# A change to a kernel

A Trainium2 kernel in Tile for eight cores. Each change is traced through the code before it is run; then its result is given, and at the end why.

## The inputs

From the reference program:

~~~python
kernel_name = 'mk_flamingo_gated_d1_seqx_r8_82ab09'
~~~

The reference program's inputs, by name, type and shape, before any split over the cores:

~~~text
x: bfloat16 [8, 128, 256]
ctx_2048: bfloat16 [8, 128, 256]
g_xattn: bfloat16 [1]
g_ffn: bfloat16 [1]
L0_xattn_Wq: bfloat16 [128, 128]
L0_xattn_bq: bfloat16 [128]
L0_xattn_Wk: bfloat16 [128, 128]
L0_xattn_bk: bfloat16 [128]
L0_xattn_Wv: bfloat16 [128, 128]
L0_xattn_bv: bfloat16 [128]
L0_xattn_Wo: bfloat16 [128, 128]
L0_xattn_bo: bfloat16 [128]
L0_ffn_w_router: bfloat16 [256, 32]
L0_ffn_corr_bias: bfloat16 [32]
L0_ffn_gate_w: bfloat16 [32, 256, 176]
L0_ffn_up_w: bfloat16 [32, 256, 176]
L0_ffn_down_w: bfloat16 [32, 176, 256]
L0_ffn_sh_gate_w: bfloat16 [256, 352]
L0_ffn_sh_up_w: bfloat16 [256, 352]
L0_ffn_sh_down_w: bfloat16 [352, 256]
~~~

## The kernel

This version passes the check below.

~~~python
import numpy as np
from concourse import bass, mybir
from concourse.libnrt import (
    PhysicalAddress,
    get_dma_mask_from_physical,
    logical_to_physical_core_id,
)
from concourse.masks import make_identity
BF = mybir.dt.bfloat16
F32 = mybir.dt.float32
F16 = mybir.dt.float16
I32 = mybir.dt.int32
ACT = mybir.ActivationFunctionType
ALU = mybir.AluOpType
AX = mybir.AxisListType
ET = mybir.EngineType
PE, POOL = ET.PE, ET.Pool
B, C, T = 8, 128, 256
NH, KC = 16, 8
SCALE = 1.0 / np.sqrt(KC)
E, M = 32, 176
NG, EG = 4, 8
NJ = EG * M // 128
EPS = 1e-5
def input_shard_spec():
    core = ("core_a", "core_b", "hbm")
    return {"x": (core, None, None), "ctx_2048": (core, None, None)}
def softmax_true_max(tc, nc, rot, psb, ident, hbf, q, kk, va, o_f):
    with tc.For_i(0, NH) as h:
        qm = rot.tile([128, T], F16, name="qm")
        nc.vector.tensor_scalar(
            out=qm[:], in0=q[:], scalar1=hbf[:, bass.ds(h, 1)], scalar2=None, op0=ALU.mult
        )
        for tt in range(2):
            f_ps = psb.tile([128, T], F32, name="f_ps", tag="b")
            nc.tensor.matmul(f_ps[:], qm[:, tt * 128 : (tt + 1) * 128], kk[:], start=True, stop=True)
            nm = rot.tile([128, 1], F32, name="nm")
            nc.vector.reduce_max(out=nm[:], in_=f_ps[:], axis=AX.X)
            nc.vector.tensor_scalar(out=nm[:], in0=nm[:], scalar1=-float(SCALE), scalar2=None, op0=ALU.mult)
            fp = rot.tile([128, T], BF, name="fp")
            nc.scalar.activation(fp[:], f_ps[:], ACT.Exp, scale=float(SCALE), bias=nm[:])
            ft_ps = psb.tile([128, 2, 128], BF, name="ft_ps", tag="b")
            ft = rot.tile([128, 2, 128], BF, name="ft")
            for s in range(2):
                nc.tensor.transpose(ft_ps[:, s, :], fp[:, s * 128 : (s + 1) * 128], ident[:])
            nc.vector.tensor_copy(out=ft[:], in_=ft_ps[:])
            vh = rot.tile([128, 2, KC + 1], F16, name="vh")
            nc.vector.tensor_copy(out=vh[:, :, None, :], in_=va[:, :, bass.ds(h, 1), :])
            po = psb.tile([128, KC + 1], F32, name="po", tag="b")
            for s in range(2):
                nc.tensor.matmul(po[:], ft[:, s, :], vh[:, s, :], start=(s == 0), stop=(s == 1))
            nc.vector.tensor_copy(out=o_f[:, tt, bass.ds(h, 1), :], in_=po[:, None, :])
def kernel(tc, ins, outs):
    nc = tc.nc
    out = outs[0]
    A = "L0_xattn_"
    F = "L0_ffn_"
    with (
        nc.allow_non_contiguous_dma("bias columns"),
        tc.sbuf_pool(name="const", bufs=1) as const,
        tc.sbuf_pool(name="wts", bufs=1) as wts,
        tc.sbuf_pool(name="work", bufs=1) as work,
        tc.sbuf_pool(name="rot", bufs=6) as rot,
        tc.psum_pool(name="psb", bufs=5) as psb,
        tc.psum_pool(name="psm", bufs=1) as psm,
        tc.psum_pool(name="psx", bufs=1) as psx,
        tc.manual_schedule(engines={ET.PE, ET.Activation, ET.DVE, ET.Pool, ET.SP}),
    ):
        nc.scalar.preload_act_table_set("natural_log_exp_and_others")
        x_sb = work.tile([128, T], BF, name="x_sb")
        c_sb = work.tile([128, T], BF, name="c_sb")
        w4 = work.tile([128, 4, 128], BF, name="w4")
        bcol = work.tile([128, 4], BF, name="bcol")
        gts = work.tile([128, 2], BF, name="gts")
        cb_b = work.tile([128, E], BF, name="cb_b")
        wr_b = work.tile([128, 2, E], BF, name="wr_b")
        shg = wts.tile([128, 2, 352], BF, name="shg")
        shu = wts.tile([128, 2, 352], BF, name="shu")
        shd = wts.tile([128, 3, 256], BF, name="shd")
        gs_, us_, gw, uw, dw = [], [], [], [], []
        for g in range(NG):
            gs_.append(wts.tile([128, EG, 2, M], BF, name=f"gs{g}"))
            us_.append(wts.tile([128, EG, 2, M], BF, name=f"us{g}"))
            gw.append(wts.tile([128, 2, EG, M], BF, name=f"gw{g}"))
            uw.append(wts.tile([128, 2, EG, M], BF, name=f"uw{g}"))
            dw.append(wts.tile([128, NJ, 256], BF, name=f"dw{g}"))
        def load_gu(stage, g, nm):
            es = slice(g * EG, (g + 1) * EG)
            nc.sync.dma_start(out=stage[g][:], in_=ins[F + nm][es].rearrange("e (p k) m -> p e k m", k=2))
        def load_d(g):
            es = slice(g * EG, (g + 1) * EG)
            nc.sync.dma_start(
                out=dw[g][:],
                in_=ins[F + "down_w"][es].rearrange("e m h -> (e m) h").rearrange("(p j) h -> p j h", j=NJ),
            )
        nc.sync.dma_start(out=x_sb[:], in_=ins["x"][0])
        nc.sync.dma_start(out=w4[:, 0, :], in_=ins[A + "Wk"][:, :])
        nc.sync.dma_start(out=w4[:, 1, :], in_=ins[A + "Wq"][:, :])
        nc.sync.dma_start(out=c_sb[:], in_=ins["ctx_2048"][0])
        nc.sync.dma_start(out=w4[:, 2, :], in_=ins[A + "Wv"][:, :])
        load_gu(gs_, 0, "gate_w")
        nc.sync.dma_start(out=w4[:, 3, :], in_=ins[A + "Wo"][:, :])
        nc.sync.dma_start(out=wr_b[:], in_=ins[F + "w_router"].rearrange("(p k) e -> p k e", k=2))
        nc.sync.dma_start(out=cb_b[:], in_=ins[F + "corr_bias"][None, :].to_broadcast((128, E)))
        nc.sync.dma_start(out=bcol[:, 2:3], in_=ins[A + "bv"][:, None])
        nc.sync.dma_start(out=bcol[:, 3:4], in_=ins[A + "bo"][:, None])
        load_gu(us_, 0, "up_w")
        nc.sync.dma_start(out=shg[:], in_=ins[F + "sh_gate_w"].rearrange("(p k) m -> p k m", k=2))
        nc.sync.dma_start(out=shu[:], in_=ins[F + "sh_up_w"].rearrange("(p k) m -> p k m", k=2))
        nc.sync.dma_start(
            out=shd[:, 0:2, :], in_=ins[F + "sh_down_w"][0:256].rearrange("(a p) h -> p a h", a=2)
        )
        nc.sync.dma_start(out=shd[:96, 2, :], in_=ins[F + "sh_down_w"][256:352])
        for g in range(1, NG):
            load_gu(gs_, g, "gate_w")
            load_gu(us_, g, "up_w")
            load_d(g - 1)
        load_d(NG - 1)
        nc.gpsimd.dma_start(out=bcol[:, 0:1], in_=ins[A + "bk"][:, None])
        nc.gpsimd.dma_start(out=bcol[:, 1:2], in_=ins[A + "bq"][:, None])
        ident = const.tile([128, 128], BF, name="ident")
        make_identity(nc, ident[:])
        nc.gpsimd.dma_start(out=gts[:, 0:1], in_=ins["g_xattn"][None, :].to_broadcast((128, 1)))
        nc.gpsimd.dma_start(out=gts[:, 1:2], in_=ins["g_ffn"][None, :].to_broadcast((128, 1)))
        every = work.tile([128, B, T], BF, name="every")
        nc.gpsimd.memset(every[:], 0.0)
        for g in range(NG):
            nc.gpsimd.tensor_copy(out=gw[g][:].rearrange("p k e m -> p e k m"), in_=gs_[g][:])
            nc.gpsimd.tensor_copy(out=uw[g][:].rearrange("p k e m -> p e k m"), in_=us_[g][:])
        eps_c = const.tile([128, 1], F32, name="eps_c")
        nc.vector.memset(eps_c[:], EPS)
        va = work.tile([128, 2, NH, KC + 1], F16, name="va")
        nc.vector.memset(va[:], 1.0)
        safe = work.tile([NH, 2], BF, name="safe")
        nc.vector.memset(safe[:], 1.0)
        def ln_scale(st, nm):
            mv = work.tile([128, 2], F32, name=nm + "mv")
            rs = work.tile([128, 1], F32, name=nm + "rs")
            nc.vector.bn_aggr(out=mv[:], in_=st)
            nc.scalar.activation(rs[:], mv[:, 1:2], ACT.Ln, bias=eps_c[:])
            nc.scalar.activation(rs[:], rs[:], ACT.Exp, scale=-0.5)
            return mv, rs
        st1 = work.tile([128, 6], F32, name="st1")
        nc.vector.bn_stats(out=st1[:], in_=x_sb[:])
        mv1, rs1 = ln_scale(st1[:], "l1")
        wT = work.tile([128, 4, 128], BF, name="wT")
        mask = const.tile([128, 4], F32, name="mask")
        nc.vector.reduce_sum(
            out=mask[:], in_=ident[:].rearrange("p (i j r) -> p j i r", i=4, j=4, r=8), axis=AX.XY
        )
        def w_transpose(i, pool, tag):
            w_ps = pool.tile([128, 128], BF, name="w_ps", tag=tag)
            nc.tensor.transpose(w_ps[:], w4[:, i, :], ident[:])
            nc.vector.tensor_copy(out=wT[:, i, :], in_=w_ps[:])
        H2 = [slice(0, 128), slice(128, 256)]
        w_transpose(0, psb, "b")
        w_transpose(1, psb, "b")
        bkq = work.tile([128, 2], F32, name="bkq")
        nc.vector.tensor_copy(out=bkq[:], in_=bcol[:, 0:2])
        xn = work.tile([128, T], F16, name="xn")
        kk = work.tile([128, T], F16, name="kk")
        q = work.tile([128, T], F16, name="q")
        k_ps = [psb.tile([128, 128], F32, name=f"k_ps{s}", tag="b") for s in range(2)]
        q_ps = [psb.tile([128, 128], F32, name=f"q_ps{s}", tag="b") for s in range(2)]
        nc.tensor.matmul(k_ps[0][:], wT[:, 0, :], c_sb[:, H2[0]], start=True, stop=True)
        for s in range(2):
            nc.vector.tensor_scalar(
                out=xn[:, H2[s]], in0=x_sb[:, H2[s]], scalar1=mv1[:, 0:1], scalar2=rs1[:],
                op0=ALU.subtract, op1=ALU.mult,
            )
            nc.tensor.matmul(q_ps[s][:], wT[:, 1, :], xn[:, H2[s]], start=True, stop=True)
            if s == 0:
                nc.tensor.matmul(k_ps[1][:], wT[:, 0, :], c_sb[:, H2[1]], start=True, stop=True)
        for s in range(2):
            nc.scalar.activation(kk[:, H2[s]], k_ps[s][:], ACT.Identity, bias=bkq[:, 0:1])
            nc.scalar.activation(q[:, H2[s]], q_ps[s][:], ACT.Identity, bias=bkq[:, 1:2])
        km = work.tile([128, 4, T], F16, name="km")
        for s in range(2):
            for j in range(4):
                nc.vector.tensor_scalar(
                    out=km[:, j, H2[s]], in0=kk[:, H2[s]], scalar1=mask[:, j : j + 1], scalar2=None, op0=ALU.mult
                )
        pT = work.tile([128, 2, 2, NH, 128], BF, name="pT")
        def scores(tt, s, i):
            sc = psb.tile([128, 4, 128], F32, name="sc", tag="b")
            for j in range(4):
                nc.tensor.matmul(
                    sc[:, j, :], km[32 * i : 32 * i + 32, j, H2[s]], q[32 * i : 32 * i + 32, H2[tt]],
                    start=True, stop=True,
                )
            nc.scalar.activation(pT[:, tt, s, 4 * i : 4 * i + 4, :], sc[:], ACT.Exp, scale=float(SCALE))
        def pv(o_ps, tt, i):
            for h in range(4 * i, 4 * i + 4):
                for s in range(2):
                    nc.tensor.matmul(
                        o_ps[:, h, :], pT[:, tt, s, h, :], va[:, s, h, :], start=(s == 0), stop=(s == 1)
                    )
        for i in range(4):
            scores(0, 0, i)
        sq = work.tile([128, 2, T], BF, name="sq")
        nc.vector.tensor_tensor(out=sq[:, 0, :], in0=q[:], in1=q[:], op=ALU.mult)
        w_transpose(2, psb, "b")
        nc.vector.tensor_tensor(out=sq[:, 1, :], in0=kk[:], in1=kk[:], op=ALU.mult)
        v_ps = psm.tile([128, 2, 128], F32, name="v_ps", tag="m")
        for s in range(2):
            nc.tensor.matmul(v_ps[:, s, :], c_sb[:, H2[s]], wT[:, 2, :], start=True, stop=True)
        hb = const.tile([128, NH], BF, name="hb")
        nc.vector.reduce_max(out=hb[:], in_=ident[:].rearrange("p (h r) -> p h r", r=KC), axis=AX.X)
        hbf = const.tile([128, NH], F32, name="hbf")
        nc.vector.tensor_copy(out=hbf[:], in_=hb[:])
        for s in range(2):
            nc.vector.tensor_copy(out=va[:, s, :, 0:KC], in_=v_ps[:, s, :].rearrange("p (h k) -> p h k", h=NH))
        tg = const.tile([128, 2], F32, name="tg")
        for i in range(4):
            scores(0, 1, i)
        nc.scalar.activation(tg[:], gts[:], ACT.Exp, scale=2.0)
        w_transpose(3, psb, "b")
        scores(1, 0, 0)
        x2_ps = [psx.tile([128, 128], F32, name="x2_ps0", tag="x0"), None]
        o_ps0 = psx.tile([128, NH, KC + 1], F32, name="o_ps0", tag="x1")
        st2 = work.tile([128, 2, 6], F32, name="st2")
        oT = [work.tile([128, 128], F16, name=f"oT{tt}") for tt in range(2)]
        def residual(tt):
            nc.tensor.matmul(x2_ps[tt][:], ident[:], x_sb[:, H2[tt]], start=True, stop=False)
        def normalize(tt, o, pool, tag):
            rec = work.tile([128, NH], F32, name="rec")
            nc.vector.reciprocal(out=rec[:], in_=o[:, :, KC])
            o_sb = work.tile([128, NH, KC], F16, name="o_sb")
            nc.vector.scalar_tensor_tensor(
                out=o_sb[:], in0=o[:, :, 0:KC], scalar=tg[:, 0:1],
                in1=rec[:, :, None].to_broadcast((128, NH, KC)), op0=ALU.mult, op1=ALU.mult,
            )
            if tt == 1:
                bn2(0)
            oT_ps = pool.tile([128, 128], F16, name="oT_ps", tag=tag)
            nc.tensor.transpose(oT_ps[:], o_sb[:].rearrange("p h k -> p (h k)"), identh[:])
            nc.vector.tensor_copy(out=oT[tt][:], in_=oT_ps[:])
        def project(tt):
            nc.tensor.matmul(x2_ps[tt][:], wT[:, 3, :], oT[tt][:], start=False, stop=True)
        def bn2(tt):
            nc.vector.bn_stats(out=st2[:, tt, :], in_=x2_ps[tt][:])
        n_ps = psm.tile([NH, 2, T], F32, name="n_ps", tag="m")
        nc.tensor.matmul(n_ps[:], hb[:], sq[:], start=True, stop=True)
        nmax = work.tile([NH, 2], F32, name="nmax")
        nc.vector.reduce_max(out=nmax[:], in_=n_ps[:], axis=AX.X)
        nc.vector.tensor_scalar(
            out=safe[:, 0:1], in0=nmax[:, 0:1], scalar1=nmax[:, 1:2], scalar2=float((60.0 / SCALE) ** 2),
            op0=ALU.mult, op1=ALU.is_le,
        )
        identh = const.tile([128, 128], F16, name="identh")
        nc.vector.tensor_copy(out=identh[:], in_=ident[:])
        scores(1, 0, 1)
        scores(1, 0, 2)
        nc.vector.tensor_scalar(out=tg[:], in0=tg[:], scalar1=1.0, scalar2=None, op0=ALU.add)
        nc.vector.reciprocal(out=tg[:], in_=tg[:])
        nc.vector.tensor_scalar(out=tg[:], in0=tg[:], scalar1=-2.0, scalar2=1.0, op0=ALU.mult, op1=ALU.add)
        for i in range(2):
            pv(o_ps0, 0, i)
        scores(1, 0, 3)
        scores(1, 1, 0)
        c_ps = psm.tile([1, 1], F32, name="c_ps", tag="m")
        nc.tensor.matmul(c_ps[:], safe[:, 0:1], safe[:, 1:2], start=True, stop=True)
        safe_i = work.tile([1, 1], I32, name="safe_i")
        nc.vector.tensor_copy(out=safe_i[:], in_=c_ps[:])
        scores(1, 1, 1)
        scores(1, 1, 2)
        for i in range(2, 4):
            pv(o_ps0, 0, i)
        scores(1, 1, 3)
        residual(0)
        o_ps1 = psm.tile([128, NH, KC + 1], F32, name="o_ps1", tag="m")
        pv(o_ps1, 1, 0)
        normalize(0, o_ps0[:], psb, "b")
        pv(o_ps1, 1, 1)
        cnt = nc.values_load(safe_i[0:1, 0:1], min_val=0, max_val=16)
        for i in range(2, 4):
            pv(o_ps1, 1, i)
        with tc.If(cnt < 16, preferred_fallthrough_block=False):
            o_f = work.tile([128, 2, NH, KC + 1], F32, name="o_f")
            softmax_true_max(tc, nc, rot, psb, ident, hbf, q, kk, va, o_f)
            nc.vector.tensor_copy(out=o_ps1[:], in_=o_f[:, 1])
            normalize(0, o_f[:, 0], psb, "b")
        project(0)
        x2_ps[1] = psx.tile([128, 128], F32, name="x2_ps1", tag="x1")
        residual(1)
        normalize(1, o_ps1[:], psb, "b")
        project(1)
        bn2(1)
        def keep_busy(n, width):
            for _ in range(n):
                nc.tensor.matmul(
                    busy[:, :width], gw[0][:, 0].rearrange("p e m -> p (e m)")[:, 0:128],
                    gs_[0][:].rearrange("p e k m -> p (e k m)")[:, 0:width], start=True, stop=True,
                )
        busy = psb.tile([128, 512], F32, name="busy", tag="b")
        keep_busy(2, 512)
        bo_ps = psm.tile([128, 1], F32, name="bo_ps", tag="m")
        nc.tensor.matmul(bo_ps[:], wT[:, 3, :], bcol[:, 2:3], start=True, stop=True)
        keep_busy(1, 512)
        keep_busy(1, 352)
        mv2, rs2 = ln_scale(st2[:], "l2")
        warm = work.tile([128, 1], F32, name="warm")
        nc.scalar.activation(warm[:], rs2[:], ACT.Silu)
        x2c = work.tile([128, T], F16, name="x2c")
        for tt in range(2):
            nc.vector.tensor_scalar(
                out=x2c[:, H2[tt]], in0=x2_ps[tt][:], scalar1=mv2[:, 0:1], scalar2=None, op0=ALU.subtract
            )
        diag = work.tile([128, 128], F16, name="diag")
        nc.vector.tensor_scalar(out=diag[:], in0=identh[:], scalar1=rs2[:], scalar2=None, op0=ALU.mult)
        boe = work.tile([128, 1], F32, name="boe")
        nc.vector.tensor_scalar(out=boe[:], in0=bo_ps[:], scalar1=bcol[:, 3:4], scalar2=None, op0=ALU.add)
        boe2 = work.tile([128, 1], F32, name="boe2")
        nc.vector.tensor_tensor(out=boe2[:], in0=boe[:], in1=tg[:, 0:1], op=ALU.mult)
        htg = const.tile([128, 1], F32, name="htg")
        nc.vector.tensor_scalar(out=htg[:], in0=tg[:, 1:2], scalar1=0.5, scalar2=None, op0=ALU.mult)
        cbp = work.tile([128, E], F32, name="cbp")
        nc.vector.tensor_scalar(out=cbp[:], in0=cb_b[:], scalar1=0.5, scalar2=None, op0=ALU.add)
        xT_ps = [psb.tile([128, 128], F32, name=f"xT_ps{k}", tag="b") for k in range(2)]
        xT = work.tile([128, 2, 128], F16, name="xT")
        for k in range(2):
            nc.tensor.matmul(
                xT_ps[k][:], x2c[:].rearrange("p (h k) -> p k h", k=2)[:, k, :], diag[:], start=True, stop=True
            )
        y_ps = [psx.tile([128, 128], F32, name=f"y_ps{tt}", tag=f"x{tt}") for tt in range(2)]
        for tt in range(2):
            nc.tensor.matmul(y_ps[tt][:], ident[:], x_sb[:, H2[tt]], start=True, stop=False)
            nc.tensor.matmul(y_ps[tt][:], wT[:, 3, :], oT[tt][:], start=False, stop=False)
        for k in range(2):
            nc.vector.tensor_copy(out=xT[:, k, :], in_=xT_ps[k][:])
        n_down = [0]
        total = 3 + NG * NJ
        def spans(n, widths):
            out_, a = [], 0
            while a < n:
                b = a
                while b < n and widths[b] == widths[a]:
                    b += 1
                out_.append((widths[a], slice(a, b)))
                a = b
            return out_
        def gu(js, widths, lhs_g, lhs_u, cbg=None, evac=False, scale=1.0):
            n = len(js)
            g_ps = psb.tile([128, 4, 128], F32, name="g_ps", tag="b")
            u_ps = psb.tile([128, 4, 128], F32, name="u_ps", tag="b")
            for ps_, lhs in ((g_ps, lhs_g), (u_ps, lhs_u)):
                for a, j in enumerate(js):
                    for k in range(2):
                        nc.tensor.matmul(
                            ps_[: widths[a], a, :], lhs(k, j), xT[:, k, :], start=(k == 0), stop=(k == 1)
                        )
            sg = rot.tile([128, 4, 128], BF, name="sg")
            hh = rot.tile([128, 4, 128], BF, name="hh")
            for w, sl in spans(n, widths):
                nc.scalar.activation(sg[:w, sl], g_ps[:w, sl], ACT.Silu)
            u = u_ps
            if evac:
                u = rot.tile([128, 4, 128], BF, name="u_sb")
                for w, sl in spans(n, widths):
                    nc.scalar.activation(
                        u[:w, sl], u_ps[:w, sl], ACT.Copy, scale=scale if isinstance(scale, float) else scale[:w]
                    )
            if cbg is not None:
                sc_ = rot.tile([128, 4, 128], BF, name="sc_")
                nc.vector.tensor_tensor(
                    out=sc_[:, :n], in0=sg[:, :n], in1=cbg[:, None, :].to_broadcast((128, n, 128)), op=ALU.mult
                )
                sg = sc_
            def mul():
                for w, sl in spans(n, widths):
                    nc.vector.tensor_tensor(out=hh[:w, sl], in0=u[:w, sl], in1=sg[:w, sl], op=ALU.mult)
                return hh
            return mul
        def comb_mul(hh, n, g):
            h2 = rot.tile([128, 4, 128], BF, name="h2")
            nc.vector.tensor_tensor(
                out=h2[:, :n], in0=hh[:, :n], in1=cb[:, g, None, :].to_broadcast((128, n, 128)), op=ALU.mult
            )
            return h2
        def down(hh, js, widths, rhs):
            n = len(js)
            n_down[0] += n
            last = n_down[0] == total
            order = [(a, tt) for a in range(n) for tt in range(2)]
            if last:
                order.sort(key=lambda at: at[1])
            for a, tt in order:
                nc.tensor.matmul(
                    y_ps[tt][:], hh[: widths[a], a, :], rhs(js[a])[:, H2[tt]], start=False,
                    stop=last and a == n - 1,
                )
        W4 = [128] * 4
        batches = [(g, js) for g in range(NG) for js in (range(0, 4), range(4, 8), range(8, 11))]
        def routed_gu(b, cbg=None, evac=False):
            g, js = batches[b]
            return gu(
                js, W4,
                lambda k, j: gw[g][:, k].rearrange("p e (q j) -> p j (e q)", j=NJ)[:, j],
                lambda k, j: uw[g][:, k].rearrange("p e (q j) -> p j (e q)", j=NJ)[:, j],
                cbg, evac,
            )
        def routed_down(b, h2):
            g, js = batches[b]
            down(h2, js, W4, lambda j: dw[g][:, j, :])
        lg_ps = psm.tile([128, E], F32, name="lg_ps", tag="m")
        for k in range(2):
            nc.tensor.matmul(lg_ps[:], xT[:, k, :], wr_b[:, k, :], start=(k == 0), stop=(k == 1))
        th = work.tile([128, E], F32, name="th")
        nc.scalar.activation(th[:], lg_ps[:], ACT.Tanh, scale=0.5)
        sh_w = [128, 128, 96]
        sh_mul = gu(
            range(3), sh_w,
            lambda k, j: shg[:, k, j * 128 : j * 128 + sh_w[j]],
            lambda k, j: shu[:, k, j * 128 : j * 128 + sh_w[j]],
            evac=True, scale=tg[:, 1:2],
        )
        sfc = work.tile([128, E], F32, name="sfc")
        nc.vector.scalar_tensor_tensor(out=sfc[:], in0=th[:], scalar=0.5, in1=cbp[:], op0=ALU.mult, op1=ALU.add)
        sig = work.tile([128, E], F32, name="sig")
        nc.vector.tensor_scalar(out=sig[:], in0=th[:], scalar1=htg[:], scalar2=htg[:], op0=ALU.mult, op1=ALU.add)
        f = sfc[:].rearrange("p (g e) -> p g e", e=4)
        ps = work.tile([128, 8, 6], F32, name="ps")
        nc.vector.tensor_tensor(out=ps[:, :, 0:3], in0=f[:, :, 0:3], in1=f[:, :, 1:4], op=ALU.add)
        nc.vector.tensor_tensor(out=ps[:, :, 3:5], in0=f[:, :, 0:2], in1=f[:, :, 2:4], op=ALU.add)
        nc.vector.tensor_tensor(out=ps[:, :, 5:6], in0=f[:, :, 0:1], in1=f[:, :, 3:4], op=ALU.add)
        gs = work.tile([128, 8], F32, name="gs")
        nc.vector.reduce_max(out=gs[:], in_=ps[:], axis=AX.X)
        muls = [routed_gu(b, evac=True) for b in range(2)]
        g8 = work.tile([128, 8], F32, name="g8")
        nc.vector.max(out=g8[:], in_=gs[:])
        pen = work.tile([128, 8], F32, name="pen")
        nc.vector.tensor_scalar(
            out=pen[:], in0=gs[:], scalar1=g8[:, 3:4], scalar2=-1e30, op0=ALU.is_lt, op1=ALU.mult
        )
        mk = work.tile([128, E], F32, name="mk")
        nc.vector.tensor_tensor(
            out=mk[:].rearrange("p (g e) -> p g e", e=4), in0=f, in1=pen[:, :, None].to_broadcast((128, 8, 4)),
            op=ALU.add,
        )
        m8 = work.tile([128, 8], F32, name="m8")
        nc.vector.max(out=m8[:], in_=mk[:])
        comb = work.tile([128, E, 16], BF, name="comb")
        cb_ps = psm.tile([128, NG, 128], BF, name="cb_ps", tag="m")
        cb = work.tile([128, NG, 128], BF, name="cb")
        def expand(e0, e1):
            n = e1 - e0
            nc.vector.scalar_tensor_tensor(
                out=comb[:, e0:e1, :],
                in0=mk[:, e0:e1, None].to_broadcast((128, n, 16)),
                scalar=m8[:, 5:6],
                in1=sig[:, e0:e1, None].to_broadcast((128, n, 16)),
                op0=ALU.is_ge,
                op1=ALU.mult,
            )
        def expand_t(g0, g1):
            for g in range(g0, g1):
                nc.tensor.transpose(
                    cb_ps[:, g, :], comb[:].rearrange("p e r -> p (e r)")[:, g * 128 : (g + 1) * 128], ident[:]
                )
        expand(0, EG)
        expand_t(0, 1)
        expand(EG, E)
        sh_h = sh_mul()
        nc.vector.tensor_copy(out=cb[:, 0, :], in_=cb_ps[:, 0, :])
        muls.append(routed_gu(2, evac=True))
        expand_t(1, NG)
        down(sh_h, range(3), sh_w, lambda j: shd[: sh_w[j], j, :])
        h2s = [comb_mul(muls[b](), len(batches[b][1]), 0) for b in range(2)]
        nc.vector.tensor_copy(out=cb[:, 1:, :], in_=cb_ps[:, 1:, :])
        h2s.append(comb_mul(muls[2](), len(batches[2][1]), 0))
        LAG = 3
        nb = len(batches)
        done = 0
        for b in range(3, nb):
            h2s.append(routed_gu(b, cb[:, batches[b][0], :])())
            while done <= b - LAG:
                routed_down(done, h2s[done])
                done += 1
        while done < nb:
            routed_down(done, h2s[done])
            done += 1
        y = work.tile([128, T], BF, name="y")
        nc.vector.tensor_scalar(out=y[:, H2[0]], in0=y_ps[0][:], scalar1=boe2[:], scalar2=None, op0=ALU.add)
        nc.scalar.activation(y[:, H2[1]], y_ps[1][:], ACT.Identity, bias=boe2[:])
        with tc.collective(replica_groups=[list(range(8))], shared_outs=[every[:]], sems=1) as cc:
            (recv,) = cc.sems
            for arm in tc.SwitchCoreId([POOL], n=256):
                rank = arm.logical % 8
                lg0 = arm.logical - rank
                par = arm.node_id_4 & 1
                src = arm.pa.phys
                dst = logical_to_physical_core_id(lg0, par, trn_type="TRN2")
                pa = PhysicalAddress.from_phys(dst, node_id=arm.node_id_4)
                if rank:
                    cc.remote_dma(
                        every[:, rank, :], y[:], remote_sem=recv, pid=pa.pnc, routing_id=pa.rid,
                        dma_engine_mask=get_dma_mask_from_physical(src, dst),
                    )
                else:
                    inc = sum(
                        bin(
                            get_dma_mask_from_physical(
                                logical_to_physical_core_id(lg0 + r, par, trn_type="TRN2"), dst
                            )
                        ).count("1")
                        for r in range(1, 8)
                    )
                    cc.wait_entry_barrier(synchronizes=[every[:]])
                    cc.wait_inc(recv, inc, acquire=[every[:]])
        nc.scalar.dma_start(out=out[0], in_=y[:])
        nc.sync.dma_start(out=out[1:8].rearrange("b c t -> c b t"), in_=every[:, 1:8, :])
~~~

## The check

Each version is built for the chip and then run in the instruction-level simulator with its race detector on. The run must end, and the outputs must be finite and agree with the reference within bounds. A version can fail by a data race, a semaphore race, a deadlock, NaN or inf, wrong values, a read of memory that it has not written, or a refusal by the build. The simulator fills memory that was never written with NaN and refuses most reads of bytes that still belong to an earlier tile. Tile gives a tile its slot at its first write; tiles of one tag take their slots in the order in which the code first writes them, while other ready work may be reordered; a deadlock over slots is found when the kernel is built. The race detector takes semaphore waits and drains, with what follows from them, as order. Queue order serves between TensorE's matmuls and transposes, except in the row-tile case below; on another engine it does not order a compute instruction's write after an earlier compute instruction's read, whatever the distance. It also counts as data races, when nothing orders them, two engines on one PSUM bank and 32-partition quadrant, reads included; two matmuls from different row tiles of one tiling mode into one bank and quadrant; and two Pool instructions in which different Q7 cores both read or both write the same 16 partitions, the cores being counted from each operand's start partition. A wait on an engine's compute instruction covers its earlier compute instructions. Most reads of SBUF or PSUM bytes last written under another tensor's name are refused, padding included.

## Change 1, to the kernel above

~~~diff
--- before.py
+++ after.py
@@ -181,16 +181,18 @@
                     out=km[:, j, H2[s]], in0=kk[:, H2[s]], scalar1=mask[:, j : j + 1], scalar2=None, op0=ALU.mult
                 )
         pT = work.tile([128, 2, 2, NH, 128], BF, name="pT")
-        def scores(tt, s, i):
+        def scores(tt, s, j):
             sc = psb.tile([128, 4, 128], F32, name="sc", tag="b")
-            for j in range(4):
+            for i in range(4):
                 nc.tensor.matmul(
-                    sc[:, j, :], km[32 * i : 32 * i + 32, j, H2[s]], q[32 * i : 32 * i + 32, H2[tt]],
+                    sc[:, i, :], km[32 * i : 32 * i + 32, j, H2[s]], q[32 * i : 32 * i + 32, H2[tt]],
                     start=True, stop=True,
                 )
-            nc.scalar.activation(pT[:, tt, s, 4 * i : 4 * i + 4, :], sc[:], ACT.Exp, scale=float(SCALE))
-        def pv(o_ps, tt, i):
-            for h in range(4 * i, 4 * i + 4):
+            nc.scalar.activation(
+                pT[:, tt, s].rearrange("p (i j) t -> p j i t", j=4)[:, j], sc[:], ACT.Exp, scale=float(SCALE)
+            )
+        def pv(o_ps, tt, j):
+            for h in range(j, NH, 4):
                 for s in range(2):
                     nc.tensor.matmul(
                         o_ps[:, h, :], pT[:, tt, s, h, :], va[:, s, h, :], start=(s == 0), stop=(s == 1)
~~~

### Trace

1. The diff, hunk by hunk.
- `scores(tt, s, i)` becomes `scores(tt, s, j)`. The inner loop now runs over `i` with `j` fixed. It touches PSUM tile `sc` (pool `psb`, tag "b", [128, 4, 128] F32 = 2048 bytes, one bank), `km`, `q`.
- The output column block of the matmul becomes `sc[:, i, :]` instead of `sc[:, j, :]`. Operand slices of `km` and `q` have the same form.
- The activation writes `pT[:, tt, s]` through a rearranged view with stride 4 in heads, instead of four adjacent heads.
- `pv(o_ps, tt, j)` runs over `h in range(j, NH, 4)` instead of `4i .. 4i+3`.
- Call sites are unchanged: `scores(0, 0, i)` for i in 0..3 and so on, and `pv(o_ps0, 0, i)`.

2. Head mapping. `mask` reduces `ident` viewed as `"p (i j r) -> p j i r"` over i and r, so `mask[p, j]` is 1 where partition p = 32i + 8j + r. `km[32i:32i+32, j]` therefore keeps only head 4i + j within row block i. The score of `km[32i.., j]` against `q[32i..]` is that of head 4i + j. In the new call, `sc[:, i, :]` holds head 4i + j.
The view `"p (i j) t -> p j i t", j=4` of `pT[:, tt, s]` ([128, 16, 128]) indexed `[:, j]` gives [128, 4, 128] over i, at head 4i + j. For j = 1 the heads are 1, 5, 9, 13. Values and shapes match `sc[:]` [128, 4, 128]. The mapping closes as correct.

3. Coverage in `pv`. `pv(o_ps, tt, 0)` uses heads 0, 4, 8, 12; `scores(tt, s, 0)` writes exactly those. The `pv(o_ps0, 0, i)` calls for i in 0..1 and 2..3 follow all eight `scores(0, s, ·)`. For tt = 1, `pv(o_ps1, 1, 0)` follows `scores(1, 1, 3)`, the last. Every head is written in `pT` before it is read, under the name `pT`. The four calls together cover 0..15 in `o_ps`. Nothing is unwritten.

4. Accumulation in `o_ps`. Per head there are two matmuls, `start=(s == 0)`, `stop=(s == 1)`, adjacent in the queue. A start clears bits over the whole bank and quadrants, but not data; an earlier head is complete by then. Order 0, 4, 8, 12 instead of 0, 1, 2, 3 changes nothing: each head's pair is closed before the next starts. `o_ps` is 16 × 9 × 4 = 576 bytes, one bank.

5. The row tiles of the score matmuls. The stationary operand is `km[32 * i : 32 * i + 32, j, H2[s]]`, 32 partitions by 128 columns, K = 32. Its start partition 32i sets the row tile: the Trainium skill's TensorE page says the row position comes from where `lhsT`/`rhs` start in SBUF. The output covers partitions 0–127, thus all four quadrants, column tile 0.
Before: with i fixed, the four matmuls into one `sc` tile all sit on row tile 32i. Four matmuls, one row tile, one bank.
After: with j fixed and i = 0, 1, 2, 3, the four matmuls into one `sc` tile sit on row tiles 0, 32, 64 and 96. All write the same bank, since `sc` occupies 2048 bytes, and all the same four quadrants.

6. Is anything ordering the four? They are successive TensorE instructions: i = 0 writes `sc[:, 0, :]`, i = 1 writes `sc[:, 1, :]`, and so on, disjoint columns. The first two have no data dependence; no wait on a semaphore stands between them in the code. The Trainium skill's PSUM page says that different row tiles cannot access the same PSUM bank at the same time, that software must synchronise them, and that two TensorE writes from different row tiles of one tiling mode into one bank and quadrant raise the collision.
Could Tile add a wait? Two TensorE instructions within one tensor receive queue order only, which suffices except across row tiles; the remedy named is a separate PSUM tile for each row tile. `tc.manual_schedule` with PE listed adds no such wait in the printed lines. So queue order is the only order, and it does not serve across row tiles.

7. Does queue order perhaps serve because matmuls start and finish in order? Starting order is not exclusion: the TensorE page shows matmuls on different row tiles starting about 4 ns apart and running concurrently. The four here have N = 128, so they overlap in time with writes to one bank. The check counts two matmuls from different row tiles of one tiling mode into one bank and quadrant. All four have K = 32 and 128 output columns, so one tiling mode. The question closes on the fault, at the first call `scores(0, 0, 0)`, matmuls i = 0 and i = 1.

8. Was the previous form exposed to the same? Consecutive `sc` tiles were on different row tiles, but in different slots of `psb` (five slots of a bank), and a slot's reuse waits for the activation that read it. No same-bank overlap across row tiles followed there. That agrees with the original passing.

9. The activation's new access. Output AP: dim 0 of 128 partitions, then 4 heads with step 4 × 128 elements, then 128 elements. BF16 in SBUF, a legal element step along the partition. `sc[:]` is read whole after four writes; the wait on the last matmul covers the earlier ones. ScalarE's read is ordered by Tile. The `pT` regions written by different j interleave but do not overlap. This place closes.

10. Remaining places: slot counts for tag "b" are unchanged, one `sc` per call with the same order of first writes. No shape grows, so no space question. The fallback inside `tc.If` uses `q`, `kk`, `va` and `o_f`, untouched. No deadlock is introduced.

11. Weighing. Values, mapping and coverage hold, so a numerical fault is not expected from arithmetic. The one fault is the bank shared by four row tiles in each `sc`, present on every schedule from the first `scores` call, with nothing but queue order between the matmuls. The forecast is a data race reported by the detector on PSUM.

Verdict before the run: it fails with a data race (chance of passing: 4 in 100).

### Result

The version failed with a data race.

~~~text
concourse.bass_interp.WorkerRaceCondition: Worker process crashed during simulation: 1 (exit code 1), 2 (exit code 1), 3 (exit code 1), 4 (exit code 1), 5 (exit code 1), 6 (exit code 1), 7 (exit code 1), 8 (exit code 1)
Worker 1 raised bass_rust.PsumBankConflict: PSUM bank conflict (core 0): PE WRITE(sc_244) and the earlier PE WRITE(sc_244) both use PSUM bank 4, partitions 0-31, and nothing orders them: the earlier instruction is PE instruction #14 and engine PE is only synchronized with PE instructions through #8. PSUM collision: two Tensor Engine matmuls from different row tiles (stationary operands at SBUF partitions 0 and 32, tiling mode 32x128) write the same PSUM bank quadrant (partitions 0-127 and 0-127) without ordering. The PE array runs different row tiles of one tiling mode concurrently; on trn2 th [cut]
Prior Instruction I-245 :  PE Matmult wait:S[Activation_88]>=4 out=[dt.float32@sc_244_set:[[512, 128], [1, 128]]] in=[dt.float16@q_219_set:[[256, 32], [1, 128]], dt.float16@km_234_set:[[1024, 32], [1, 128]]] start_tensor_calc=True stop_tensor_calc=True tile_size=(32, 128) tile_position=(0, 0) ldweights=False  layer=timed_kernel
Current Instruction I-246 :  PE Matmult out=[dt.float32@sc_244_set+128:[[512, 128], [1, 128]]] in=[dt.float16@q_219_set+8192:[[256, 32], [1, 128]], dt.float16@km_234_set+32768:[[1024, 32], [1, 128]]] start_tensor_calc=True stop_tensor_calc=True tile_size=(32, 128) tile_position=(32, 0) ldweights=False  layer=timed_kernel
Prior Instruction Traceback:
File "kernel.py", line 201, in kernel
scores(0, 0, i)
File "kernel.py", line 187, in scores
nc.tensor.matmul(
Current Instruction Traceback:
File 
~~~

## Trying a fix

Steps 5 to 7 found it: I-245 and I-246 are the i = 0 and i = 1 matmuls of `scores(0, 0, i)` at its first call, tile positions (0, 0) and (32, 0), both writing `sc_244` in bank 4. The patch gives each row tile of a call its own PSUM tile.

~~~diff
--- before.py
+++ after.py
@@ -183,13 +183,12 @@
         pT = work.tile([128, 2, 2, NH, 128], BF, name="pT")
         def scores(tt, s, j):
-            sc = psb.tile([128, 4, 128], F32, name="sc", tag="b")
+            sc = [psb.tile([128, 128], F32, name=f"sc{i}", tag="b") for i in range(4)]
             for i in range(4):
                 nc.tensor.matmul(
-                    sc[:, i, :], km[32 * i : 32 * i + 32, j, H2[s]], q[32 * i : 32 * i + 32, H2[tt]],
+                    sc[i][:], km[32 * i : 32 * i + 32, j, H2[s]], q[32 * i : 32 * i + 32, H2[tt]],
                     start=True, stop=True,
                 )
-            nc.scalar.activation(
-                pT[:, tt, s].rearrange("p (i j) t -> p j i t", j=4)[:, j], sc[:], ACT.Exp, scale=float(SCALE)
-            )
+            for i in range(4):
+                nc.scalar.activation(pT[:, tt, s, 4 * i + j, :], sc[i][:], ACT.Exp, scale=float(SCALE))
         def pv(o_ps, tt, j):
             for h in range(j, NH, 4):
~~~

Four live `sc` tiles take four of the five `psb` slots, one bank and one row tile each. A slot's next writer waits for the activation that read it, and that activation waited for its matmul. PSUM stays at eight banks. The new risk is slot pressure on tag "b", but every tile there is read soon after its write and nothing holds five at once. Head 4i + j still reaches its place in `pT`, so a pass is likely. Chance of passing: 91 in 100.

The patched version passed the check.

The pass confirms that four `sc` tiles, one row tile each, cure the race; it was not run on a chip. The change's order, `i` inside a fixed `j`, stays. Given up are the single activation per call, now four, and slot room: a call takes four of five slots. "every tile there is read soon after its write" is false: `busy`, also tag "b", is never read, though `keep_busy` writes it. "nothing holds five at once" is false too: the next call's `sc0` can take the fifth slot while the four before it still wait for their activations. That is no deadlock, since those activations do not need the new tile.

## Why change 1 failed

By the Trainium skill's PSUM page, TensorE writes from different row tiles of one tiling mode into one bank and quadrant must be ordered by software; queue order does not do it, and disjoint columns do not help. Before the change `i` was fixed within each `sc`, so a bank held one row tile until its slot was released.

On a chip such writes are harmful too: that page measured error 1004 at 4 or more fp32 columns per matmul, and these have 128. This kernel itself was not run on one.

The trace in hindsight. Steps 5 to 7 decided it and hold. The result settles step 6's question whether Tile would add a wait between the matmuls: none is there. The pass of the patched version supports the head mapping of step 2 and the `pv` coverage of step 3, which it keeps. The strided activation of step 9 was never tested: the first run stopped at the matmuls, and the patch writes one head at a time. Step 11 named no second fault, and none showed.

To carry over. When a change alters which matmuls write one PSUM bank, list the start partition of each one's stationary operand: different row tiles of one tiling mode that write one bank and quadrant with no wait or explicit drain between them race even at disjoint columns, and TensorE queue order does not separate them.
